# A change to a kernel

A Trainium2 kernel in raw Bass. Each change is traced through the code before it is run; then its result is given, and at the end why.

## The reference

~~~python
import numpy as np
import jax
import jax.numpy as jnp
def _softmax(x, axis=-1):
    return jax.nn.softmax(x, axis=axis)
def _gelu(x):
    return jax.nn.gelu(x, approximate=True)
def _silu(x):
    return jax.nn.silu(x)
def _sigmoid(x):
    return jax.nn.sigmoid(x)
def _layernorm(x, axis=-1, eps=1e-05):
    m = jnp.mean(x, axis=axis, keepdims=True)
    v = jnp.var(x, axis=axis, keepdims=True)
    return (x - m) / jnp.sqrt(v + eps)
def _scatter_add(tgt, idx, src, axis=0):
    return tgt.at[idx].add(src)
def _segment_sum(src, seg, n):
    return jax.ops.segment_sum(src, seg, n)
kernel_name = 'mk_conv_attn_hybrid_d2_conv_nchw512_r2_15d6fb'
def setup_inputs(seed: int=0):
    np.random.seed(seed)
    _w = jnp.asarray
    def _rec_inputs():
        import jax
        import jax.numpy as jnp
        _gk = jax.random.key(seed)
        x = 7.22e-05 + 1 * jax.random.normal(jax.random.fold_in(_gk, 1), (4, 256, 32, 32), jnp.float32)
        return x
    x = _rec_inputs()
    def _L0_conv_setup():
        import jax, jax.numpy as jnp
        import numpy as np
        B, C, H, W = (4, 256, 32, 32)
        RED = 8
        MID = C // RED
        key = jax.random.key(seed)
        ks = jax.random.split(key, 7)
        s = 0.02
        return {'x': jax.random.normal(ks[0], (B, C, H, W), dtype=jnp.float32), 'Wq': jax.random.normal(ks[1], (MID, C), dtype=jnp.float32) * s, 'bq': jnp.zeros((MID,), dtype=jnp.float32), 'Wk': jax.random.normal(ks[2], (MID, C), dtype=jnp.float32) * s, 'bk': jnp.zeros((MID,), dtype=jnp.float32), 'Wv': jax.random.normal(ks[3], (C, C), dtype=jnp.float32) * s, 'bv': jnp.zeros((C,), dtype=jnp.float32), 'alpha': jnp.ones((1,), dtype=jnp.float32)}
    _L0_conv_all = _L0_conv_setup()
    _L0_conv_in = {k: v for k, v in _L0_conv_all.items() if k in ('Wq', 'bq', 'Wk', 'bk', 'Wv', 'bv', 'alpha')}
    del _L0_conv_all
    def _L1_attn_setup():
        import jax, jax.numpy as jnp
        import numpy as np
        key = jax.random.key(seed)
        k1, k2 = jax.random.split(key)
        x = jax.random.normal(k1, (4, 1024, 256), dtype=jnp.float32)
        proxy = jax.random.normal(k2, (16, 256), dtype=jnp.float32)
        return {'x': x, 'proxy': proxy}
    _L1_attn_all = _L1_attn_setup()
    _L1_attn_in = {k: v for k, v in _L1_attn_all.items() if k in ('proxy',)}
    del _L1_attn_all
    def _L1_ffn_setup():
        import jax, jax.numpy as jnp
        import numpy as np
        E = 8
        TOP_K = 2
        H = 256
        DFF = 1024
        B, S = (4, 1024)
        key = jax.random.key(seed)
        k0, k1, k2, k3 = jax.random.split(key, 4)
        return {'hidden_states': jax.random.normal(k0, (B, S, H), jnp.float32), 'gate_w': jax.random.normal(k1, (E, H), jnp.float32) * 0.01, 'w1': jax.random.normal(k2, (E, H, DFF), jnp.float32) * (1.0 / np.sqrt(H)), 'b1': jnp.zeros((E, DFF), jnp.float32), 'w2': jax.random.normal(k3, (E, DFF, H), jnp.float32) * (1.0 / np.sqrt(DFF)), 'b2': jnp.zeros((E, H), jnp.float32)}
    _L1_ffn_all = _L1_ffn_setup()
    _L1_ffn_in = {k: v for k, v in _L1_ffn_all.items() if k in ('gate_w', 'w1', 'b1', 'w2', 'b2')}
    del _L1_ffn_all
    return {'x': x, 'L0_conv_Wq': _L0_conv_in['Wq'], 'L0_conv_bq': _L0_conv_in['bq'], 'L0_conv_Wk': _L0_conv_in['Wk'], 'L0_conv_bk': _L0_conv_in['bk'], 'L0_conv_Wv': _L0_conv_in['Wv'], 'L0_conv_bv': _L0_conv_in['bv'], 'L0_conv_alpha': _L0_conv_in['alpha'], 'L1_attn_proxy': _L1_attn_in['proxy'], 'L1_ffn_gate_w': _L1_ffn_in['gate_w'], 'L1_ffn_w1': _L1_ffn_in['w1'], 'L1_ffn_b1': _L1_ffn_in['b1'], 'L1_ffn_w2': _L1_ffn_in['w2'], 'L1_ffn_b2': _L1_ffn_in['b2']}
def reference(x, L0_conv_Wq, L0_conv_bq, L0_conv_Wk, L0_conv_bk, L0_conv_Wv, L0_conv_bv, L0_conv_alpha, L1_attn_proxy, L1_ffn_gate_w, L1_ffn_w1, L1_ffn_b1, L1_ffn_w2, L1_ffn_b2):
    import jax
    import jax.numpy as jnp
    def _L0_conv_ref(x, Wq, bq, Wk, bk, Wv, bv, alpha):
        import jax, jax.numpy as jnp
        import numpy as np
        B, C, H, W = (4, 256, 32, 32)
        RED = 8
        MID = C // RED
        b, c, h, w = x.shape
        n = h * w
        xf = x.reshape(b, c, n)
        q = jnp.einsum('mc,bcn->bmn', Wq, xf) + bq[None, :, None]
        k = jnp.einsum('mc,bcn->bmn', Wk, xf) + bk[None, :, None]
        v = jnp.einsum('oc,bcn->bon', Wv, xf) + bv[None, :, None]
        energy = jnp.einsum('bmi,bmj->bij', q, k)
        wmat = jax.nn.softmax(energy, axis=-1)
        y = jnp.einsum('bcj,bij->bci', v, wmat)
        y = y.reshape(b, c, h, w)
        return alpha[0] * y + x
    def _L1_attn_ref(x, proxy):
        import jax, jax.numpy as jnp
        import numpy as np
        num_proxies = proxy.shape[0]
        prods = jnp.einsum('pd,bsd->bps', proxy, x)
        y = jnp.cumsum(prods[..., None] * x[:, None, :, :], axis=2)
        w = jax.nn.softmax(prods / jnp.sqrt(jnp.float32(num_proxies)), axis=1)
        out = jnp.einsum('bps,bpsd->bsd', w, y)
        return out
    def _L1_ffn_ref(hidden_states, gate_w, w1, b1, w2, b2):
        import jax, jax.numpy as jnp
        import numpy as np
        E = 8
        TOP_K = 2
        H = 256
        DFF = 1024
        B, S = (4, 1024)
        b, s, h = hidden_states.shape
        flat = hidden_states.reshape(-1, h)
        logits = flat @ gate_w.T
        top_vals, top_idx = jax.lax.top_k(logits, TOP_K)
        top_w = jax.nn.softmax(top_vals, axis=-1)
        combine = jnp.sum(jax.nn.one_hot(top_idx, E, dtype=flat.dtype) * top_w[..., None], axis=1)
        out = jnp.zeros_like(flat)
        for e in range(E):
            hdn = jax.nn.gelu(flat @ w1[e] + b1[e])
            out = out + combine[:, e:e + 1] * (hdn @ w2[e] + b2[e])
        return out.reshape(b, s, h)
    def _gn(v, G=32, eps=1e-05):
        B_, C_, H_, W_ = v.shape
        g = v.reshape(B_, G, C_ // G, H_, W_)
        m = jnp.mean(g, axis=(2, 3, 4), keepdims=True)
        s = jnp.var(g, axis=(2, 3, 4), keepdims=True)
        return ((g - m) / jnp.sqrt(s + eps)).reshape(v.shape)
    def _ln_c(v, eps=1e-06):
        m = jnp.mean(v, axis=1, keepdims=True)
        s = jnp.var(v, axis=1, keepdims=True)
        return (v - m) / jnp.sqrt(s + eps)
    def _ln_t(v, eps=1e-05):
        m = jnp.mean(v, axis=-1, keepdims=True)
        s = jnp.var(v, axis=-1, keepdims=True)
        return (v - m) / jnp.sqrt(s + eps)
    def _to_tokens(v):
        B_, C_, H_, W_ = v.shape
        return v.reshape(B_, C_, H_ * W_).transpose(0, 2, 1)
    def _from_tokens(t, like):
        B_, C_, H_, W_ = like.shape
        return t.transpose(0, 2, 1).reshape(B_, C_, H_, W_)
    x = _L0_conv_ref(x, L0_conv_Wq, L0_conv_bq, L0_conv_Wk, L0_conv_bk, L0_conv_Wv, L0_conv_bv, L0_conv_alpha)
    t = _to_tokens(x)
    t = t + _L1_attn_ref(_ln_t(t), L1_attn_proxy)
    t = t + _L1_ffn_ref(_ln_t(t), L1_ffn_gate_w, L1_ffn_w1, L1_ffn_b1, L1_ffn_w2, L1_ffn_b2)
    x = _from_tokens(t, x)
    return x
_drawn_inputs = setup_inputs
def setup_inputs(seed=0):
    import zlib
    import numpy as np
    out = dict(_drawn_inputs(seed))
    spreads = {'L0_conv_bq': (0.0, 0.8),
     'L0_conv_bk': (0.0, 0.8),
     'L0_conv_bv': (0.0, 0.1),
     'L1_ffn_b1': (0.0, 0.8),
     'L1_ffn_b2': (0.0, 0.8)}
    factors = {'L1_ffn_gate_w': 8.0, 'L1_ffn_w1': 8.0, 'L1_ffn_w2': 8.0}
    for name, (base, spread) in spreads.items():
        noise = np.random.default_rng([zlib.crc32(name.encode()), seed]).standard_normal(out[name].shape)
        drawn = base * np.exp(spread * noise) if base else spread * noise
        out[name] = jnp.asarray(drawn.astype(out[name].dtype))
    for name, factor in factors.items():
        out[name] = (out[name] * factor).astype(out[name].dtype)
    return out
~~~

## The kernel

This version passes the check below. Parts that the changes do not touch are left out, as marked.

~~~python
from contextlib import ExitStack
import concourse.bass as bass
from concourse import mybir
from concourse.alu_op_type import AluOpType as ALU
F32 = mybir.dt.float32
F32R = mybir.dt.float32r
BF16 = mybir.dt.bfloat16
I32 = mybir.dt.int32
U32 = mybir.dt.uint32
ACT = mybir.ActivationFunctionType
AX = mybir.AxisListType
P = 128
B, C, N = 4, 256, 1024
KT = C // P
IT = N // P
NT = B * IT
TOK = B * N
MID = 32
HALF = 512
NP = 16
# ... lines 21 to 28 stand in the diff
LN_EPS = 1e-5
# ... lines 30 to 35 stand in the diff
def mm3(eng, out, lhs, rhs, first, last):
    (lh, ll), (rh, rl) = lhs, rhs
    eng.matmul(out, ll, rh, start=first, stop=False)
    eng.matmul(out, lh, rl, start=False, stop=False)
    return eng.matmul(out, lh, rh, start=False, stop=last)
class Fixed:
    def __init__(self, keep):
        self.proxy, self.gate = keep("proxy", [P, KT, NP]), keep("gate", [P, KT, E])
        self.causal = keep("causal", [P, P])
        self.before = keep("before", [P, P], BF16)
# ... lines 46 to 52 left out
class Norm:
    def __init__(self, keep, sem, name, fixed):
# ... lines 55 to 57 left out
        self.stat_d, self.mv_d, self.var_d, self.std_d, self.shift_d, self.done = (
            sem(name + "_" + n) for n in ("stats", "mean_var", "var", "inv_std", "shift", "applied"))
# ... lines 60 to 68 left out
    def scale_and_shift(self, pool, c):
# ... lines 70 to 73 left out
        pool.tensor_tensor(inv_std, self.mv[:, :, 1], self.fixed.eps[:, :], ALU.add).then_inc(self.var_d, 1)
# ... lines 75 to 77 left out
        pool.tensor_tensor(shift, shift, inv_std, ALU.mult).then_inc(self.shift_d, 1)
# ... lines 79 to 86 left out
def build(nc, x_ch, x_tok, wqk3, bqk3, wv_t, bv, alpha, proxy_t, gate_t, w1, b1_t, w2, b2, out):
    wsplit = nc.dram_tensor("wsplit", [E, P, WROW], F32, kind="Internal").ap()
    normed = nc.dram_tensor("normed", [TOK + P, C], F32, kind="Internal").ap()
    places = nc.dram_tensor("places", [SLOTS, 2], I32, kind="Internal").ap()
    with ExitStack() as outer:
        def sem(name):
            return outer.enter_context(nc.semaphore(name))
# ... lines 94 to 96 left out
        wbuf = keep("wbuf", [P, 2, WROW], F32R)
        ident = keep("ident", [P, P])
# ... lines 99 to 105 left out
        tabs = keep("tabs", [P, 6, TILES], I32)
        bias1, bias2 = keep("bias1", [P, E, FT]), keep("bias2", [P, E, C])
        stage_b(nc, sem, tok, ident, fixed, xn, norm1, record_out, tabs, bias1, bias2, normed, places, b1_t, b2, out)
        stage_c(nc, sem, wbuf, ident, tabs, bias1, bias2, wsplit, normed, places, out)
def stage_a(nc, sem, tok, wbuf, ident, fixed, xraw, xn, norm1, record_out, wsplit, normed, places, proxy_t, gate_t,
            x_ch, x_tok, wqk3, bqk3, wv_t, bv, alpha, w1, w2):
    with ExitStack() as ctx:
        def sb(name, shape, dt=F32):
            return ctx.enter_context(nc.sbuf_tensor(name, shape, dt))
# ... lines 115 to 134 left out
        wqk_in, consts, x_in, tok_in = sem("a_wqk_in"), sem("a_consts"), sem("a_x_in"), sem("a_tok_in")
        ident0, ident_ok, wsm_hi, wsm_ok = sem("a_ident0"), sem("a_ident"), sem("a_wsm_hi"), sem("a_wsm")
        x_hi, x_split = sem("a_x_hi"), sem("a_x_split")
        qk_mm, qk_full, qk_hi, qk_ok = sem("a_qk_mm"), sem("a_qk_full"), sem("a_qk_hi"), sem("a_qk_ok")
        v_mm, v_full, v_hi, v_ok = sem("a_v_mm"), sem("a_v_full"), sem("a_v_hi"), sem("a_v_ok")
        scored, maxed, exped = sem("a_scored"), sem("a_maxed"), sem("a_exped")
        turned, pt_hi, pt_ok = sem("a_turned"), sem("a_pt_hi"), sem("a_pt_ok")
        recip, scaled = sem("a_recip"), sem("a_scaled")
        summed, added = sem("a_summed"), sem("a_added")
        set0, norm_set, padding_ok = sem("a_set0"), sem("a_norm_set"), sem("a_padding")
        routing_in = sem("a_routing_in")
        w_in, w_hi, w_lo = [sem("a_w1_in"), sem("a_w2_in")], sem("a_w_hi"), sem("a_w_lo")
        w_out = [[sem(f"a_w{part + 1}_out{par}") for part in range(2)] for par in range(2)]
# ... lines 148 to 153 left out
        def _(sp):
# ... lines 155 to 160 left out
            sp.wait_ge(x_in, 16)
            sp.wait_ge(consts, 64)
            sp.dma_start(tok[:, :, :], x_tok.rearrange("(g p) c -> p g c", p=P)).then_inc(tok_in, 16)
            sp.dma_start(fixed.proxy[:, :, :], proxy_t.rearrange("(k p) n -> p k n", p=P)).then_inc(routing_in, 16)
            sp.dma_start(fixed.gate[:, :, :], gate_t.rearrange("(k p) n -> p k n", p=P)).then_inc(routing_in, 16)
            def load(e, part):
                src = (w1, w2)[part][bass.ds(e, 1)].rearrange("a (k p) f -> p (a k) f", p=P)
                dst = wraw[:, part].rearrange("p (k f) -> p k f", k=(KT, FT)[part])
                sp.dma_start(dst, src).then_inc(w_in[part], 16)
            def store(i, par, part):
                at = slice(part * W2AT, (part + 1) * W2AT)
                sp.dma_start(wsplit[bass.ds(i + 2, 1)].rearrange("a p w -> (a p) w")[:, at],
                             wbuf[:, par, at].bitcast(F32)).then_inc(w_out[par][part], 16)
            load(2, 0)
            load(2, 1)
            with sp.Fori(0, E // 2 - 1) as h:
                for par in range(2):
                    for part in range(2):
                        wait_apart(sp, w_lo, done((h * 2 + par) * 2 + part))
                        load((h * 2 + (par + 3)) % E, part)
                        store(h * 2 + par, par, part)
            for part in range(2):
                wait_apart(sp, w_lo, done((E - 2) * 2 + part))
                load(1, part)
            for s in w_out[0] + w_out[1]:
                sp.wait_ge(s, 16 * (E // 2))
            sp.wait_ge(routing_in, 32)
        @block.gpsimd
        def _(pool):
            pool.sem_inc(w_lo, CREDIT)
            for s in (v_ok, norm1.var_d, norm1.std_d, norm1.shift_d):
                pool.sem_inc(s, CREDIT)
            for s in w_out[0] + w_out[1]:
                pool.sem_inc(s, 16)
            pool.memset(ident[:, :], 0.0).then_inc(ident0, 1)
            pool.wait_ge(ident0, 1)
            pool.affine_select(out=ident[:, :], in_=ident[:, :], compare_op=ALU.not_equal, fill=1.0,
                               base=0, pattern=[[-1, P]], channel_multiplier=1).then_inc(ident_ok, 1)
            pool.memset(fixed.causal[:, :], 1.0).then_inc(set0, 1)
            pool.memset(fixed.before[:, :], 1.0).then_inc(set0, 1)
# ... lines 201 to 224 left out
            pool.dma_start(normed[TOK:TOK + P, :], zero_row[:, :]).then_inc(record_out[1], 16)
            def image(b, more):
                for ch in range(4):
                    pool.wait_ge(v_hi, done(b * 4 + ch))
                    pool.tensor_tensor(vl[:, 2 * ch:2 * ch + 2, :], vf[:, ch % 2].rearrange("p (j c) -> p j c", j=2),
                                       vh[:, 2 * ch:2 * ch + 2, :].bitcast(F32), ALU.subtract).then_inc(v_ok, 1)
                for par in range(2):
                    for part in range(2):
                        if more and (par, part) == (0, 1):
                            pool.wait_ge(x_hi, b + 3)
                            pool.tensor_tensor(xl[:, :, :], xraw[:, :, :], xh[:, :, :].bitcast(F32),
                                               ALU.subtract).then_inc(x_split, 1)
                        pool.wait_ge(w_hi, (b * 4 + (par * 2 + part + 1)) * 2)
                        at, n = part * W2AT, W2AT // 2
                        pool.tensor_tensor(wbuf[:, par, at + n:at + 2 * n], wraw[:, part],
                                           wbuf[:, par, at:at + n].bitcast(F32), ALU.subtract).then_inc(w_lo, 1)
# ... lines 241 to 247 left out
        def _(act):
# ... lines 249 to 253 left out
            def whole_qk(b, kind):
                act.wait_ge(qk_mm, done(b * 2 + kind))
                act.wait_ge(turned, done(b * IT - 2 + kind))
                act.activation(qkf[:, kind], (ps_sc, ps_pt[0])[kind][0:3 * MID, :], ACT.Identity,
                               bias=bqk[:, kind:kind + 1]).then_inc(qk_full, 1)
            def image(b, more):
# ... lines 260 to 275 left out
                def weights_high(it):
                    par, part, half = it // 4, it // 2 % 2, it % 2
# ... lines 278 to 280 left out
                    at, n = part * W2AT, W2AT // 4
# ... lines 282 to 322 left out
        def _(dve):
# ... lines 324 to 336 left out
            def stack(b, kind):
# ... lines 338 to 341 left out
                at = slice(MID, 2 * MID) if kind == 0 else slice(2 * MID, 3 * MID)
# ... lines 343 to 394 left out
        def _(pe):
# ... lines 396 to 399 left out
            def project_qk(b, kind):
# ... lines 401 to 406 left out
                for n in range(N // HALF):
                    cols = slice(n * HALF, (n + 1) * HALF)
# ... lines 409 to 412 left out
            def image(b, more):
                pe.wait_ge(pt_ok, done(b * IT - 1))
                def project_v(ch):
# ... lines 416 to 418 left out
                    for j in range(2):
                        rows = slice((2 * ch + j) * P, (2 * ch + j + 1) * P)
# ... lines 421 to 424 left out
                def score(it):
# ... lines 426 to 429 left out
                    for n in range(N // HALF):
                        cols = slice(n * HALF, (n + 1) * HALF)
# ... lines 432 to 470 left out
def stage_b(nc, sem, tok, ident, fixed, xn, norm1, record_out, tabs, bias1, bias2, normed, places, b1_t, b2, out):
    with ExitStack() as ctx:
        def sb(name, shape, dt=F32):
            return ctx.enter_context(nc.sbuf_tensor(name, shape, dt))
        def ps(name, shape):
            return ctx.enter_context(nc.psum_tensor(name, shape, F32))
# ... lines 477 to 499 left out
        count_i, tiles_i = sb("count_i", [P, E], I32), sb("tiles_i", [P, E], I32)
        n_tiles, ends = sb("n_tiles", [P, E]), sb("ends", [P, E])
        past, picked = sb("past", [P, TILES, E]), sb("picked", [P, TILES, E])
        passed, starts, first = sb("passed", [P, TILES]), sb("starts", [P, TILES]), sb("first", [P, TILES])
        expert, expert_i = sb("expert", [P, TILES]), sb("expert_i", [P, TILES], I32)
# ... lines 505 to 512 left out
        ps_count = ps_small[:, 0:E]
# ... lines 514 to 531 left out
        def steps(eng, body):
            for i in range(-2, 1):
                body(i, i % 2)
            with eng.Fori(0, CH // 2 - 2) as k:
                for j in range(2):
                    body(k * 2 + (1 + j), 1 - j)
            for i in range(CH - 3, CH + 1):
                body(i, i % 2)
# ... lines 540 to 543 left out
        def _(sp):
# ... lines 545 to 547 left out
            def body(i, par):
# ... lines 549 to 561 left out
        def _(pool):
            for s in (norm2.var_d, norm2.std_d, norm2.shift_d):
                pool.sem_inc(s, CREDIT)
            def scatter(c, par):
                wait_apart(pool, record_d, done(c))
                for k, b in [(k, b) for k in range(2) for b in range(B)]:
                    pool.indirect_dma_start(
                        out=places, out_offset=bass.IndirectOffsetOnAxis(ap=place[:, par, k, b:b + 1], axis=0),
                        in_=record[:, par, k, b, :], in_offset=None).then_inc(record_out[par], 16)
            def body(i, par):
# ... lines 572 to 584 left out
        def _(act):
# ... lines 586 to 595 left out
            def body(i, par):
# ... lines 597 to 623 left out
        def _(dve):
# ... lines 625 to 671 left out
            def mark(c):
# ... lines 673 to 675 left out
                for k in range(2):
                    last = dve.tensor_tensor(hot[:, k], fixed.expert_id[:, :].unsqueeze(1).to_broadcast([P, B, E]),
# ... lines 678 to 682 left out
                dve.tensor_tensor(chose[:, :, :], hot[:, 0], hot[:, 1], ALU.add).then_inc(chose_d, 1)
            def find_places(c, par):
                dve.wait_ge(rank_mm, done(c))
                dve.tensor_tensor(rank[:, :, :], ps_rank.rearrange("p (b e) -> p b e", b=B),
                                  fixed.place0[:, :].unsqueeze(1).to_broadcast([P, B, E]), ALU.add).then_inc(rank_d, 1)
                dve.wait_ge(rank_d, done(c))
                for k in range(2):
                    last = dve.tensor_tensor(hot_rank[:, k], hot[:, k], rank[:, :, :], ALU.mult)
                last.then_inc(hotrank_d, 1)
                dve.tensor_reduce(newly[:, :], chose[:, :, :].rearrange("p b e -> p e b"), AX.X, ALU.add).then_inc(newly_d, 1)
                dve.wait_ge(newly_d, done(c))
                dve.tensor_tensor(counts_m[:, :], counts_m[:, :], newly[:, :], ALU.add).then_inc(count_d, 1)
                dve.wait_ge(gexp_d, done(c))
                dve.tensor_scalar(gap_den[:, :], gap_exp[:, :], 1.0, None, ALU.add).then_inc(den_d, 1)
                dve.wait_ge(hotrank_d, done(c))
                dve.tensor_reduce(place_f[:, :, :], hot_rank[:, :, :, :], AX.X, ALU.add).then_inc(placef_d, 1)
# ... lines 699 to 707 left out
                dve.wait_ge(place_d, c * 2 + (CREDIT + 2))
                dve.tensor_scalar(fixed.token_id[:, :], fixed.token_id[:, :], float(P), None, ALU.add).then_inc(tokid_d, 1)
                dve.tensor_tensor(record[:, par, 1, :, 1].bitcast(F32), gap_exp[:, :], record[:, par, 0, :, 1].bitcast(F32),
                                  ALU.mult).then_inc(record_d, 1)
                dve.wait_ge(tokid_d, done(c))
            def body(i, par):
# ... lines 714 to 732 left out
            def make_table():
                n = 0
                def then(instruction):
                    nonlocal n
                    n += 1
                    instruction.then_inc(table_step, 1)
                    dve.wait_ge(table_step, n)
# ... lines 740 to 747 stand in the diff
                then(dve.tensor_tensor(past[:, :, :], fixed.tile_id[:, :].unsqueeze(2).to_broadcast([P, TILES, E]),
                                       per_tile(ends[:, :]), ALU.is_ge))
                then(dve.tensor_reduce(passed[:, :], past[:, :, :], AX.X, ALU.add))
# ... lines 751 to 757 stand in the diff
                dve.tensor_scalar(tabs[:, T_NEXT, :], expert[:, :], 1.0, float(E - 1), ALU.add, ALU.min)
                dve.memset(tabs[:, T_FIRST, 0:1], 0)
                dve.tensor_tensor(first[:, 1:TILES], expert[:, 1:TILES], expert[:, 0:TILES - 1], ALU.is_gt)
                then(dve.tensor_copy(expert_i[:, :], expert[:, :]))
                dve.tensor_scalar(tabs[:, T_BUFFER, :], expert_i[:, :], 1, None, ALU.bitwise_and)
                then(dve.scalar_tensor_tensor(out=tabs[:, T_FIRST, 1:TILES], in0=expert[:, 1:TILES], scalar=float(E - 1),
                                              in1=first[:, 1:TILES], op0=ALU.is_lt, op1=ALU.mult))
# ... lines 765 to 768 left out
        def _(pe):
            for s in (t1_mm, prod_mm, pw_mm, a_mm, state_mm, out_mm, t2_mm, logit_mm, rank_mm):
                pe.sem_inc(s, CREDIT)
# ... lines 772 to 803 left out
            def turn_products(c, par):
                pe.wait_ge(pw_d, done(c))
                pe.wait_ge(state_d, done(c - 1))
                for j, src in enumerate((prod[:, par], prod_w)):
                    for b in range(B):
                        at = (j * B + b) * P
# ... lines 810 to 823 left out
            def body(i, par):
# ... lines 825 to 856 left out
            pe.matmul(ps_count, fixed.ones[:, :], counts_m[:, :], start=True, stop=True).then_inc(counted, 1)
T_EXPERT, T_PLACE, T_FIRST, T_NEXT, T_BUFFER, T_TOTAL = range(6)
def stage_c(nc, sem, wbuf, ident, tabs, bias1, bias2, wsplit, normed, places, out):
    with ExitStack() as ctx:
        def sb(name, shape, dt=F32):
            return ctx.enter_context(nc.sbuf_tensor(name, shape, dt))
# ... lines 863 to 889 stand in the diff
                start = lo + SLOT
                loops = (hi - 1 - AHEAD - start) // SLOT
                for u in range(lo, start):
                    body(u, u % SLOT)
                with eng.Fori(0, loops) as k:
                    for i in range(SLOT):
                        body(k * SLOT + (start + i), (start + i) % SLOT)
                u = start + loops * SLOT
            for u in range(u, end + 1):
                body(u, u % SLOT)
        def within(u, lo, hi):
            return not isinstance(u, int) or lo <= u < hi
        def all_tiles(eng, run):
            run(0, USUAL)
            with eng.If(entry(eng, T_TOTAL, 0, TILES) > USUAL):
                run(USUAL, TILES)
        def later(u, step):
            return not isinstance(u, int) or u >= step
        def entry(eng, row, u, top):
            return eng.value_load(tabs[0:1, row, bass.ds(u, 1)], min_val=0, max_val=top)
        def before(u, slot):
            return u // SLOT if isinstance(u, int) else (u - slot) // SLOT
        block = ctx.enter_context(nc.Block())
# ... lines 913 to 946 stand in the diff
                    sp.wait_ge(record_in, (TILES - AHEAD) * 16)
            all_tiles(sp, run)
        @block.gpsimd
        def _(pool):
            for s in (from_d, to_d):
# ... lines 952 to 1117 stand in the diff
           L1_attn_proxy, L1_ffn_gate_w, L1_ffn_w1, L1_ffn_b1, L1_ffn_w2, L1_ffn_b2):
    import numpy as np
    import concourse.bacc as bacc
    from concourse.bass_utils import run_bass_kernel_spmd
    flat = np.asarray(x).reshape(B, C, N)
    wq, wk, wv = (np.asarray(w) for w in (L0_conv_Wq, L0_conv_Wk, L0_conv_Wv))
    laid = {
# ... lines 1125 to 1148 left out
~~~

## The check

Each version is built for the chip and then run in the instruction-level simulator with its race detector on. The run must end, and the outputs must be finite and agree with the reference within bounds. A version can fail by a data race, a semaphore race, a deadlock, NaN or inf, wrong values, a read of memory that it has not written, or a refusal by the build. The simulator fills memory that was never written with NaN and refuses most reads of bytes that still belong to an earlier tile.

## Change 1, to the kernel above

~~~diff
--- before.py
+++ after.py
@@ -21,8 +21,10 @@
 E, F = 8, 1024
 FT = F // P
 CAP = TOK
-TILES = 2 * TOK // P + E - 1
-USUAL = 2 * TOK // P + E // 2
+PAIR = 2 * P
+TILES = 2 * TOK // PAIR + E - 1
+USUAL = 2 * TOK // PAIR + E // 2
+QUARTERS = 4
 SLOTS = -(-(E * CAP + E * P) // (P * P)) * P * P
 WROW = 2 * KT * F + 2 * FT * C
 W2AT = 2 * KT * F
@@ -30,6 +32,8 @@
 CREDIT = 2
 def done(i):
     return i + (CREDIT + 1)
+def quarter(u, q):
+    return u * QUARTERS + (q + 1 + QUARTERS)
 def wait_apart(eng, sem, value):
     eng.wait_ge(sem, value)
     eng.nop(nofuse=True)
@@ -740,8 +744,8 @@
                 def per_tile(x):
                     return x.unsqueeze(1).to_broadcast([P, TILES, E])
                 dve.wait_ge(counted, 1)
-                then(dve.tensor_scalar(count_i[:, :], ps_count, float(P - 1), None, ALU.add))
-                then(dve.tensor_scalar(tiles_i[:, :], count_i[:, :], P.bit_length() - 1, None, ALU.arith_shift_right))
+                then(dve.tensor_scalar(count_i[:, :], ps_count, float(PAIR - 1), None, ALU.add))
+                then(dve.tensor_scalar(tiles_i[:, :], count_i[:, :], PAIR.bit_length() - 1, None, ALU.arith_shift_right))
                 then(dve.tensor_scalar(n_tiles[:, :], tiles_i[:, :], 1.0, None, ALU.max))
                 then(dve.tensor_tensor_scan(ends[:, :], fixed.ones[:, 0:E], n_tiles[:, :], 0.0, ALU.mult, ALU.add))
                 dve.tensor_copy(tabs[:, T_TOTAL, 0:1], ends[:, E - 1:E])
@@ -751,7 +755,7 @@
                 then(dve.tensor_tensor(picked[:, :, :], past[:, :, :], per_tile(n_tiles[:, :]), ALU.mult))
                 then(dve.tensor_reduce(starts[:, :], picked[:, :, :], AX.X, ALU.add))
                 then(dve.tensor_tensor(starts[:, :], fixed.tile_id[:, :], starts[:, :], ALU.subtract))
-                then(dve.scalar_tensor_tensor(out=tabs[:, T_PLACE, :], in0=passed[:, :], scalar=float(CAP // P),
+                then(dve.scalar_tensor_tensor(out=tabs[:, T_PLACE, :], in0=passed[:, :], scalar=float(CAP // PAIR),
                                               in1=starts[:, :], op0=ALU.mult, op1=ALU.add))
                 then(dve.tensor_scalar(expert[:, :], passed[:, :], float(E - 1), None, ALU.min))
                 dve.tensor_copy(tabs[:, T_EXPERT, :], expert[:, :])
@@ -863,27 +867,24 @@
         def ps(name, shape):
             return ctx.enter_context(nc.psum_tensor(name, shape, F32))
         SLOT = 4
-        records = sb("records", [P, TILES, 2], I32)
-        from_row, to_row = sb("from_row", [P, SLOT], I32), sb("to_row", [P, 2], I32)
-        x = sb("x_rows", [P, SLOT, C])
-        xth, xtl = sb("xth", [P, 2, KT, P], F32R), sb("xtl", [P, 2, KT, P], F32R)
-        h = sb("h", [P, F])
-        hb = sb("hb", [P, FT, P])
-        g = sb("g", [P, FT, P])
-        gh, gl = sb("gh", [P, 2, FT, P], F32R), sb("gl", [P, 2, FT, P], F32R)
-        yb, y = sb("yb", [P, C]), sb("y", [P, 2, C])
-        ps_x = ps("ps_x", [P, KT * P])
-        ps_h = ps("ps_h", [P, F])
-        ps_ht = ps("ps_ht", [P, F])
+        records = sb("records", [P, TILES, 2, 2], I32)
+        from_row, to_row = sb("from_row", [P, SLOT, 2], I32), sb("to_row", [P, 2], I32)
+        x = sb("x_rows", [P, SLOT, 2, C])
+        xth, xtl = sb("xth", [P, KT, PAIR], F32R), sb("xtl", [P, KT, PAIR], F32R)
+        g = sb("g", [P, FT, PAIR])
+        gh, gl = sb("gh", [P, FT, PAIR], F32R), sb("gl", [P, FT, PAIR], F32R)
+        yb, y = sb("yb", [P, 2, C]), sb("y", [P, 2, C])
+        ps_x = ps("ps_x", [P, KT, PAIR])
+        ps_h = ps("ps_h", [P, FT, PAIR])
         ps_y = [ps(f"ps_y{i}", [P, HALF]) for i in range(2)]
         opening_records, first_records, record_in = sem("c_opening_records"), sem("c_first_records"), sem("c_record_in")
         w_in = [sem("c_w1_in"), sem("c_w2_in")]
         x_in = [sem(f"c_x_in{i}") for i in range(SLOT)]
         y_out, from_d, to_d = sem("c_y_out"), sem("c_from_row"), sem("c_to_row")
-        xt_mm, h_mm, ht_mm, y_mm = sem("c_xt_mm"), sem("c_h_mm"), sem("c_ht_mm"), sem("c_y_mm")
-        xh_d, h_d, g_d = sem("c_x_high"), sem("c_h"), sem("c_g")
-        xl_d, hb_d, gh_d, gl_d, yb_d, y_d = (sem("c_" + n) for n in ("x_low", "hb", "g_high", "g_low", "yb", "y"))
-        AHEAD, LEAD = 8, 5
+        xt_mm, h_mm, y_mm = sem("c_xt_mm"), sem("c_h_mm"), sem("c_y_mm")
+        xh_d, g_d = sem("c_x_high"), sem("c_g")
+        xl_d, gh_d, gl_d, yb_d, y_d = (sem("c_" + n) for n in ("x_low", "g_high", "g_low", "yb", "y"))
+        AHEAD, LEAD = 6, 3
         def steps(eng, body, lo, hi, end):
             u = lo
             if hi == USUAL:
@@ -913,34 +914,38 @@
         @block.sync
         def _(sp):
             def load_record(u, loaded):
-                at = entry(sp, T_PLACE, u, SLOTS // P - 1)
-                sp.dma_start(records[:, bass.ds(u, 1), :].rearrange("p a r -> p (a r)"),
-                             places.rearrange("(t p) r -> t p r", p=P)[bass.ds(at, 1)].rearrange("a p r -> (a p) r")
-                             ).then_inc(loaded, 16)
-            def load_weights(part, expert, buffer, cond=None):
-                at = slice(part * W2AT, (part + 1) * W2AT)
-                sp.dma_start(wbuf[:, bass.ds(buffer, 1), at].rearrange("p a w -> p (a w)").bitcast(F32),
-                             wsplit[bass.ds(expert, 1)].rearrange("a p w -> (a p) w")[:, at],
-                             **({} if cond is None else {"cond": cond})).then_inc(w_in[part], 16)
+                at = entry(sp, T_PLACE, u, SLOTS // PAIR - 1)
+                sp.dma_start(records[:, bass.ds(u, 1), :, :].rearrange("p a h r -> p (a h) r"),
+                             places.rearrange("(t h p) r -> t p h r", h=2, p=P)[bass.ds(at, 1)].rearrange(
+                                 "a p h r -> (a p) h r")).then_inc(loaded, 16)
+            def load_w1(u, par):
+                expert = entry(sp, T_EXPERT, u, E - 1)
+                wait_apart(sp, h_mm, quarter(u - 2, QUARTERS - 1))
+                if later(u, 2):
+                    wait_apart(sp, w_in[0], (u - 1) * 16)
+                sp.dma_start(wbuf[:, par, 0:W2AT].bitcast(F32),
+                             wsplit[bass.ds(expert, 1)].rearrange("a p w -> (a p) w")[:, 0:W2AT]).then_inc(w_in[0], 16)
+            def load_w2(u):
+                first = entry(sp, T_FIRST, u, 1)
+                nxt = entry(sp, T_NEXT, u, E - 1)
+                buffer = entry(sp, T_BUFFER, u, 1)
+                wait_apart(sp, y_mm, done(u - 1))
+                if later(u, 1):
+                    wait_apart(sp, w_in[1], u * 16)
+                sp.dma_start(wbuf[:, bass.ds(1 - buffer, 1), W2AT:].rearrange("p a w -> p (a w)").bitcast(F32),
+                             wsplit[bass.ds(nxt, 1)].rearrange("a p w -> (a p) w")[:, W2AT:], cond=first).then_inc(w_in[1], 16)
             for u in range(AHEAD):
-                load_record(u, opening_records if u < 2 else first_records)
+                load_record(u, opening_records if u < 1 else first_records)
             def run(lo, hi):
                 def body(u, slot):
                     if lo == 0 and within(u + AHEAD, AHEAD, TILES):
                         if later(u, 1):
                             wait_apart(sp, record_in, u * 16)
                         load_record(u + AHEAD, record_in)
-                    for part, used in enumerate((h_mm, y_mm)):
-                        t = u - 2 * part
-                        if within(t, max(lo - 1, 0), hi - 1):
-                            first = entry(sp, T_FIRST, t, 1)
-                            nxt = entry(sp, T_NEXT, t, E - 1)
-                            buffer = entry(sp, T_BUFFER, t, 1)
-                            wait_apart(sp, used, done(t - 1))
-                            if later(t, 1):
-                                wait_apart(sp, w_in[part], t * 16)
-                            load_weights(part, nxt, 1 - buffer, cond=first)
-                steps(sp, body, max(lo - 1, 0), hi, hi)
+                    if within(u, max(lo - 1, 0), hi - 1):
+                        load_w1(u + 1, (slot + 1) % 2)
+                        load_w2(u)
+                steps(sp, body, max(lo - 1, 0), hi, hi - 2)
                 for part in range(2):
                     sp.wait_ge(w_in[part], (hi - 1) * 16)
                 if lo == 0:
@@ -952,166 +957,165 @@
                 pool.sem_inc(s, CREDIT)
             def gather(u, slot):
                 if later(u, SLOT):
-                    wait_apart(pool, x_in[slot], before(u, slot) * 16)
+                    wait_apart(pool, x_in[slot], before(u, slot) * 32)
                 if later(u, AHEAD):
                     wait_apart(pool, record_in, (u - (AHEAD - 1)) * 16)
-                pool.tensor_copy(from_row[:, slot:slot + 1], records[:, bass.ds(u, 1), 0]).then_inc(from_d, 1)
+                pool.tensor_copy(from_row[:, slot], records[:, bass.ds(u, 1), :, 0].rearrange("p a h -> p (a h)")
+                                 ).then_inc(from_d, 1)
                 if later(u, SLOT):
                     wait_apart(pool, xt_mm, done(u - SLOT))
                 wait_apart(pool, from_d, done(u))
-                pool.indirect_dma_start(out=x[:, slot, :], out_offset=None, in_=normed,
-                                        in_offset=bass.IndirectOffsetOnAxis(ap=from_row[:, slot:slot + 1], axis=0)
-                                        ).then_inc(x_in[slot], 16)
-            def scatter(u, par):
+                for half in range(2):
+                    pool.indirect_dma_start(out=x[:, slot, half, :], out_offset=None, in_=normed,
+                                            in_offset=bass.IndirectOffsetOnAxis(ap=from_row[:, slot, half:half + 1], axis=0)
+                                            ).then_inc(x_in[slot], 16)
+            def scatter_half(u, half):
+                wait_apart(pool, y_d, u * 2 + (half + 1 + CREDIT))
+                pool.indirect_dma_start(out=out, out_offset=bass.IndirectOffsetOnAxis(ap=to_row[:, half:half + 1], axis=0),
+                                        in_=y[:, half, :], in_offset=None, compute_op=ALU.add).then_inc(y_out, 16)
+            def scatter_first(u):
                 if later(u, 1):
-                    wait_apart(pool, y_out, u * 16)
-                pool.tensor_copy(to_row[:, par:par + 1], records[:, bass.ds(u, 1), 0]).then_inc(to_d, 1)
-                wait_apart(pool, y_d, done(u))
+                    wait_apart(pool, y_out, u * 32)
+                pool.tensor_copy(to_row[:, :], records[:, bass.ds(u, 1), :, 0].rearrange("p a h -> p (a h)")).then_inc(to_d, 1)
                 wait_apart(pool, to_d, done(u))
-                pool.indirect_dma_start(out=out, out_offset=bass.IndirectOffsetOnAxis(ap=to_row[:, par:par + 1], axis=0),
-                                        in_=y[:, par, :], in_offset=None, compute_op=ALU.add).then_inc(y_out, 16)
+                scatter_half(u, 0)
+            def scatter_second(u):
+                wait_apart(pool, y_out, u * 32 + 16)
+                scatter_half(u, 1)
             def run(lo, hi):
                 def body(u, slot):
+                    if within(u - 1, lo, hi):
+                        scatter_first(u - 1)
                     if within(u + LEAD, lo, hi):
                         gather(u + LEAD, (slot + LEAD) % SLOT)
-                    if within(u - 2, lo, hi):
-                        scatter(u - 2, slot % 2)
+                    if within(u - 1, lo, hi):
+                        scatter_second(u - 1)
                 for u in range(lo, min(lo + LEAD, hi)):
-                    if u == 2:
-                        wait_apart(pool, first_records, (AHEAD - 2) * 16)
+                    if u == 1:
+                        wait_apart(pool, first_records, (AHEAD - 1) * 16)
                     gather(u, u % SLOT)
-                steps(pool, body, lo, hi, hi + 1)
-                pool.wait_ge(y_out, hi * 16)
-            pool.wait_ge(opening_records, 32)
+                steps(pool, body, lo, hi, hi)
+                pool.wait_ge(y_out, hi * 32)
+            pool.wait_ge(opening_records, 16)
             all_tiles(pool, run)
         @block.scalar
         def _(act):
-            for s in (xh_d, h_d, g_d):
-                act.sem_inc(s, CREDIT)
-            def x_high(u, par):
+            act.sem_inc(xh_d, CREDIT)
+            act.sem_inc(g_d, QUARTERS)
+            def x_high(u):
                 act.wait_ge(xt_mm, done(u))
-                act.wait_ge(h_mm, done(u - 2))
-                act.activation(xth[:, par], ps_x[:, :].rearrange("p (k t) -> p k t", k=KT), ACT.Copy).then_inc(xh_d, 1)
+                act.wait_ge(h_mm, quarter(u - 1, QUARTERS - 1))
+                act.activation(xth[:, :, :], ps_x[:, :, :], ACT.Copy).then_inc(xh_d, 1)
+            def gelu(u):
+                e = entry(act, T_EXPERT, u, E - 1)
+                for q in range(QUARTERS):
+                    act.wait_ge(h_mm, quarter(u, q))
+                    act.wait_ge(gl_d, quarter(u - 1, q))
+                    for f in (2 * q, 2 * q + 1):
+                        last = act.activation(g[:, f, :], ps_h[:, f, :], ACT.Gelu_apprx_tanh,
+                                              bias=bias1[:, bass.ds(e, 1), f:f + 1].rearrange("p a f -> p (a f)"))
+                    last.then_inc(g_d, 1)
             def run(lo, hi):
                 def body(u, slot):
-                    par = slot % 2
-                    if within(u, lo, hi):
-                        act.wait_ge(h_mm, done(u))
-                        act.wait_ge(ht_mm, done(u - 1))
-                        act.activation(h[:, :], ps_h[:, :], ACT.Copy).then_inc(h_d, 1)
-                    if within(u + 2, lo, hi):
-                        x_high(u + 2, par)
-                    if within(u, lo, hi):
-                        act.wait_ge(hb_d, done(u))
-                        act.wait_ge(gl_d, done(u - 1))
-                        act.activation(g[:, :, :], hb[:, :, :], ACT.Gelu_apprx_tanh).then_inc(g_d, 1)
-                x_high(lo, lo % 2)
-                x_high(lo + 1, (lo + 1) % 2)
+                    gelu(u)
+                    if within(u + 1, lo, hi):
+                        x_high(u + 1)
+                x_high(lo)
                 steps(act, body, lo, hi, hi - 1)
             all_tiles(act, run)
         @block.vector
         def _(dve):
-            for s in (xl_d, hb_d, gh_d, gl_d, yb_d, y_d):
+            for s in (xl_d, yb_d, y_d):
                 dve.sem_inc(s, CREDIT)
-            def x_low(u, par):
+            for s in (gh_d, gl_d):
+                dve.sem_inc(s, QUARTERS)
+            def x_low(u):
                 dve.wait_ge(xh_d, done(u))
-                dve.tensor_tensor(xtl[:, par], ps_x[:, :].rearrange("p (k t) -> p k t", k=KT), xth[:, par].bitcast(F32),
-                                  ALU.subtract).then_inc(xl_d, 1)
-            def result(u, par):
+                dve.tensor_tensor(xtl[:, :, :], ps_x[:, :, :], xth[:, :, :].bitcast(F32), ALU.subtract).then_inc(xl_d, 1)
+            def result(u):
                 e = entry(dve, T_EXPERT, u, E - 1)
                 dve.wait_ge(y_mm, done(u))
-                dve.wait_ge(y_d, done(u - 1))
-                dve.tensor_tensor(yb[:, :], ps_y[par][:, 0:C], bias2[:, bass.ds(e, 1), :].rearrange("p a c -> p (a c)"),
-                                  ALU.add).then_inc(yb_d, 1)
-                if later(u, 2):
-                    dve.wait_ge(y_out, (u - 1) * 16)
-                dve.wait_ge(yb_d, done(u))
-                share = records[:, bass.ds(u, 1), 1].bitcast(F32)
-                dve.tensor_scalar(y[:, par, :], yb[:, :], share, None, ALU.mult).then_inc(y_d, 1)
+                dve.wait_ge(y_d, u * 2 + CREDIT)
+                for half in range(2):
+                    dve.tensor_tensor(yb[:, half], ps_y[half][:, 0:C], bias2[:, bass.ds(e, 1), :].rearrange("p a c -> p (a c)"),
+                                      ALU.add).then_inc(yb_d, 1)
+                for half in range(2):
+                    if later(u, 1):
+                        dve.wait_ge(y_out, (u - 1) * 32 + (half + 1) * 16)
+                    dve.wait_ge(yb_d, u * 2 + (half + 1 + CREDIT))
+                    share = records[:, bass.ds(u, 1), half, 1].bitcast(F32)
+                    dve.tensor_scalar(y[:, half, :], yb[:, half], share, None, ALU.mult).then_inc(y_d, 1)
+            def split_g(u):
+                dve.wait_ge(y_mm, done(u - 1))
+                for q in range(QUARTERS):
+                    fs = slice(2 * q, 2 * q + 2)
+                    dve.wait_ge(g_d, quarter(u, q))
+                    dve.tensor_copy(gh[:, fs], g[:, fs]).then_inc(gh_d, 1)
+                    dve.wait_ge(gh_d, quarter(u, q))
+                    dve.tensor_tensor(gl[:, fs], g[:, fs], gh[:, fs].bitcast(F32), ALU.subtract).then_inc(gl_d, 1)
             def run(lo, hi):
                 def body(u, slot):
-                    par = slot % 2
-                    if within(u - 2, lo, hi):
-                        result(u - 2, par)
+                    if within(u - 1, lo, hi):
+                        result(u - 1)
                     if within(u, lo, hi):
-                        e = entry(dve, T_EXPERT, u, E - 1)
-                        dve.wait_ge(ht_mm, done(u))
-                        dve.wait_ge(g_d, done(u - 1))
-                        bias = bias1[:, bass.ds(e, 1), :].rearrange("p a f -> p (a f)").unsqueeze(2).to_broadcast([P, FT, P])
-                        dve.tensor_tensor(hb[:, :, :], ps_ht[:, :].rearrange("p (f t) -> p f t", f=FT), bias,
-                                          ALU.add).then_inc(hb_d, 1)
-                    if within(u + 2, lo, hi):
-                        x_low(u + 2, par)
-                    if within(u, lo, hi):
-                        dve.wait_ge(g_d, done(u))
-                        dve.wait_ge(y_mm, done(u - 2))
-                        dve.tensor_copy(gh[:, par], g[:, :, :]).then_inc(gh_d, 1)
-                        dve.wait_ge(gh_d, done(u))
-                        dve.tensor_tensor(gl[:, par], g[:, :, :], gh[:, par].bitcast(F32), ALU.subtract).then_inc(gl_d, 1)
-                x_low(lo, lo % 2)
-                x_low(lo + 1, (lo + 1) % 2)
+                        split_g(u)
+                    if within(u + 1, lo, hi):
+                        x_low(u + 1)
+                x_low(lo)
                 if lo == 0:
-                    dve.wait_ge(opening_records, 32)
-                    dve.wait_ge(first_records, (AHEAD - 2) * 16)
-                steps(dve, body, lo, hi, hi + 1)
+                    dve.wait_ge(opening_records, 16)
+                    dve.wait_ge(first_records, (AHEAD - 1) * 16)
+                steps(dve, body, lo, hi, hi)
             all_tiles(dve, run)
         @block.tensor
         def _(pe):
-            for s in (xt_mm, h_mm, ht_mm, y_mm):
+            for s in (xt_mm, y_mm):
                 pe.sem_inc(s, CREDIT)
+            pe.sem_inc(h_mm, QUARTERS)
             def turn_x(u, slot):
-                pe.wait_ge(x_in[slot], (before(u, slot) + 1) * 16)
+                pe.wait_ge(x_in[slot], (before(u, slot) + 1) * 32)
                 pe.wait_ge(xl_d, done(u - 1))
-                for k in range(KT):
-                    last = pe.transpose(ps_x[:, k * P:(k + 1) * P], x[:, slot, k * P:(k + 1) * P], ident[:, :])
+                for half in range(2):
+                    for k in range(KT):
+                        last = pe.transpose(ps_x[:, k, half * P:(half + 1) * P], x[:, slot, half, k * P:(k + 1) * P], ident[:, :])
                 last.then_inc(xt_mm, 1)
-            def weights(u, part):
-                buffer = entry(pe, T_BUFFER, u, 1)
-                both = wbuf[:, bass.ds(buffer, 1), part * W2AT:(part + 1) * W2AT].rearrange("p a w -> p (a w)")
-                rows = (KT, FT)[part]
+            def high_and_low(both, rows):
                 return [both[:, i * W2AT // 2:(i + 1) * W2AT // 2].rearrange("p (k n) -> p k n", k=rows) for i in range(2)]
             def layer1(u, par):
-                wh, wl = weights(u, 0)
+                wh, wl = high_and_low(wbuf[:, par, 0:W2AT], KT)
                 if later(u, 1):
                     pe.wait_ge(w_in[0], u * 16)
                 pe.wait_ge(xl_d, done(u))
-                pe.wait_ge(h_d, done(u - 1))
-                for n in range(F // HALF):
-                    cols = slice(n * HALF, (n + 1) * HALF)
-                    for k in range(KT):
-                        last = mm3(pe, ps_h[:, cols], (xth[:, par, k], xtl[:, par, k]), (wh[:, k, cols], wl[:, k, cols]),
-                                   k == 0, k == KT - 1)
-                last.then_inc(h_mm, 1)
-            def turn_h(u):
-                pe.wait_ge(h_d, done(u))
-                pe.wait_ge(hb_d, done(u - 1))
-                for f in range(FT):
-                    last = pe.transpose(ps_ht[:, f * P:(f + 1) * P], h[:, f * P:(f + 1) * P], ident[:, :])
-                last.then_inc(ht_mm, 1)
-            def layer2(u, par):
-                wh, wl = weights(u, 1)
+                for q in range(QUARTERS):
+                    pe.wait_ge(g_d, quarter(u - 1, q))
+                    for f in (2 * q, 2 * q + 1):
+                        cols = slice(f * P, (f + 1) * P)
+                        for k in range(KT):
+                            last = mm3(pe, ps_h[:, f, :], (wh[:, k, cols], wl[:, k, cols]), (xth[:, k], xtl[:, k]),
+                                       k == 0, k == KT - 1)
+                    last.then_inc(h_mm, 1)
+            def layer2(u):
+                buffer = entry(pe, T_BUFFER, u, 1)
+                wh, wl = high_and_low(wbuf[:, bass.ds(buffer, 1), W2AT:].rearrange("p a w -> p (a w)"), FT)
                 if later(u, 1):
                     pe.wait_ge(w_in[1], u * 16)
-                pe.wait_ge(gl_d, done(u))
-                pe.wait_ge(yb_d, done(u - 2))
+                pe.wait_ge(yb_d, u * 2 + CREDIT)
                 for f in range(FT):
-                    last = mm3(pe, ps_y[par][:, 0:C], (gh[:, par, f], gl[:, par, f]), (wh[:, f], wl[:, f]),
-                               f == 0, f == FT - 1)
+                    if f % 2 == 0:
+                        pe.wait_ge(gl_d, quarter(u, f // 2))
+                    for half in range(2):
+                        rows = slice(half * P, (half + 1) * P)
+                        last = mm3(pe, ps_y[half][:, 0:C], (gh[:, f, rows], gl[:, f, rows]), (wh[:, f], wl[:, f]),
+                                   f == 0, f == FT - 1)
                 last.then_inc(y_mm, 1)
             def run(lo, hi):
                 def body(u, slot):
-                    par = slot % 2
-                    if within(u, lo, hi):
-                        layer1(u, par)
-                    if within(u - 2, lo, hi):
-                        layer2(u - 2, par)
-                    if within(u, lo, hi):
-                        turn_h(u)
-                    if within(u + 2, lo, hi):
-                        turn_x(u + 2, (slot + 2) % SLOT)
+                    layer1(u, slot % 2)
+                    if within(u + 1, lo, hi):
+                        turn_x(u + 1, (slot + 1) % SLOT)
+                    layer2(u)
                 turn_x(lo, lo % SLOT)
-                turn_x(lo + 1, (lo + 1) % SLOT)
-                steps(pe, body, lo, hi, hi + 1)
+                steps(pe, body, lo, hi, hi - 1)
             all_tiles(pe, run)
 INPUTS = ["x_ch", "x_tok", "wqk3", "bqk3", "wv_t", "bv", "alpha", "proxy_t", "gate_t", "w1", "b1_t", "w2", "b2"]
 def kernel(x, L0_conv_Wq, L0_conv_bq, L0_conv_Wk, L0_conv_bk, L0_conv_Wv, L0_conv_bv, L0_conv_alpha,
~~~

### Trace

1. Hunks in order.
- Constants: `PAIR` = 256, `TILES` = 32+7 = 39, `USUAL` = 32+4 = 36, `QUARTERS`, and `quarter(u, q)` = 4u+q+5.
- Table: counts round up to pairs, and `T_PLACE` uses `CAP // PAIR` = 16.
- Stage C buffers: `h`, `hb`, `ps_ht` go, and `x`, `g`, `yb`, `records`, `ps_x`, `ps_h` change shape. `h_d`, `hb_d`, `ht_mm` go, with `AHEAD` 6 and `LEAD` 3.
- SP: `load_w1` every tile into `wbuf[:, par, 0:W2AT]`, `load_w2` under `cond=first`.
- Pool: two gathers and two scatters per tile.
- ACT: `gelu` straight from `ps_h` with bias.
- DVE: `split_g` by quarters, `result` by halves.
- PE: `layer1` writes transposed output, and `turn_h` goes.

2. Table. With `PAIR.bit_length() - 1` = 8, (count+255)>>8 gives pair tiles. The place is 16·expert + index, in units of 256 rows, so an expert's region still starts at expert·4096. `SLOTS` = 49152, so the top place is 191; the last use is about 128 plus a small index. The padding records come from left-out lines. Nothing here goes out of range.

3. PSUM. `ps_x` is 2·256·4 = 2048 bytes, one bank. `ps_h` is 8·256·4 = 8192 bytes, four banks. The two `ps_y` make two, so seven banks in all. Quarter q is f = 2q and 2q+1, exactly bank q. Does the second f's `start` hurt the first? The Trainium skill's PSUM page says the first matmul clears bits over the bank, not data, and f = 2q is finished after its k loop. The finished sum survives.

4. `ps_h` and `g` handshakes. `g_d` and `h_mm` start at 4. At u = 0, `quarter(-1, q)` = q+1, at most 4, so it passes. At u = 10, q = 2 PE waits `g_d` for 4·9+2+5 = 43, reached after 39 real increments, which are the activations through tile 9 quarter 2. ACT waits `gl_d` for the same count before rewriting `g`, and DVE's `gl` follows `gh` through `gh_d`. `split_g` waits `y_mm` done(u-1) before overwriting `gh` and `gl`. These are ordered.

5. `xth` and `xtl` are now single. `x_high(u)` waits `h_mm` quarter(u-1, 3), so `layer1(u-1)` has read both; `x_low(u)` follows `xh_d`. `turn_x(u+1)` waits `xl_d` done(u) before rewriting `ps_x`. Closed.

6. Pool. `x_in[slot]` rises by 32 per tile, and consumers wait only for the full 32, so two DMAs sharing it are harmless. `scatter_second` waits `y_out` u·32+16, so the two accumulating scatters never overlap. `result` waits `(u - 1) * 32 + (half + 1) * 16` before rewriting `y[:, half]`, and `y_d` is u·2+half+3 with a credit of 2. For u = 6 `gather` waits `record_in` 16, which is the first later record. The counts agree.

7. Operands and space. The new matmul has lhs [128,128] and rhs [128,256] with output [128,256], legal. The ACT bias is a [P,1] column, and the f partition matches `bias1`. Space: `x` +4 KiB, `g` +4 KiB, `yb` +1 KiB, `h` and `hb` −8 KiB, so about 1.1 KiB of growth. No refusal shows.

8. Progress. PE runs `layer1(u)`, `turn_x(u+1)`, `layer2(u)`; ACT runs `gelu(u)`, `x_high(u+1)`; DVE runs `result(u-1)`, `split_g(u)`, `x_low(u+1)`. Each wait points to an earlier body or an earlier item on the producer. `layer1(u)` needs `w_in[0]` 16u: SP has issued load u in body u-1. The last loads end at hi-1, matching `(hi - 1) * 16`. No cycle.

9. The moved weight read. Previously a load happened only when `T_FIRST` was 1, and it read `T_NEXT`. `T_FIRST` of tile 0 is memset to 0, so the first load came at the first tile of expert 1 and fetched expert 2. Now `load_w1(u)` reads `wsplit[T_EXPERT[u]]` with no `cond`. Who writes `wsplit[0]` and `wsplit[1]`?

10. Stage A order: `load(2, …)` first, then `load((h * 2 + (par + 3)) % E, part)` for h = 0..2, giving experts 3,4,5,6,7,0, and at last `load(1, part)`. `store(h * 2 + par, …)` runs for i = 0..5 and writes `wsplit[i + 2]`, rows 2 to 7. Splits 6 and 7, which are experts 0 and 1, remain in `wbuf` par 0 and par 1 with no store. The closing wait confirms it: each `w_out` needs 16·4 = 64, made of the pool's credit of 16 plus three stores of 16. A fourth store is not accounted for. No hunk touches stage A.

11. First trips. Tile 0 uses `wbuf[:, 0]` as stage A left it: correct. SP body u = 0 calls `load_w1(1, 1)`: `quarter(-1, 3)` = 4 is met by credit, and the DMA reads `wsplit[T_EXPERT[1]]`. With about 1024 rows per expert tile 1 belongs to expert 0. If expert 0 had one tile, it would be expert 1. Either row has no writer. The read also replaces the good expert-1 split in `wbuf[:, 1]`. `load_w1(2)` repeats this for buffer 0.

12. Could `cond` or a wait avert it? `load_w1` has no `cond`, and no wait can supply absent bytes. `load_w2` stays under `first`, where `T_NEXT` is at least 2, so its reads are of written rows. The unwritten row is filled with NaN.

13. Forecast. Semaphores, banks and shapes hold up. The certain fault, on every schedule, is the DMA of DRAM rows of `wsplit` that nobody wrote, at tile 1. It is met as a read of unwritten memory, with NaN in the values as the alternative face of the same fault.

Verdict before the run: it reads memory that it has not written, or goes out of bounds (chance of passing: 4 in 100).

### Result

The version produced NaN or inf.

~~~text
NonfiniteError: wsplit has 524288 nan elements, 100%
~~~

## Trying a fix

Steps 9 to 11 found this fault: `load_w1` reads rows 0 and 1 of `wsplit`, which stage A never stores. The message's 524288 NaN elements are one such read, P * W2AT = 128 * 4096, at 100% because the whole first part of the row is unwritten. A repair can store both first parts.

~~~diff
--- before.py
+++ after.py
@@ -187,6 +187,10 @@
                 wait_apart(sp, w_lo, done((E - 2) * 2 + part))
                 load(1, part)
-            for s in w_out[0] + w_out[1]:
-                sp.wait_ge(s, 16 * (E // 2))
+            for par in range(2):
+                wait_apart(sp, w_lo, done((E - 2 + par) * 2))
+                store(par - 2, par, 0)
+            for par in range(2):
+                sp.wait_ge(w_out[par][0], 16 * (E // 2 + 1))
+                sp.wait_ge(w_out[par][1], 16 * (E // 2))
             sp.wait_ge(routing_in, 32)
         @block.gpsimd
~~~

`store(-2, 0, 0)` and `store(-1, 1, 0)` write rows 0 and 1 once `w_lo` reaches 15 and 17, after both last loads are issued, so no wait closes a cycle. Each first-part `w_out` then ends at 16 + 4 * 16 = 80, which SP awaits. Second parts of these rows stay unread, since `T_NEXT` is at least 2 where `T_FIRST` is 1. The risks are the unprinted `w_out` waits and a stage C fault that the NaN hid; both look small. Chance of passing: 85 in 100.

The patched version passed the check.

The pass confirms that storing the w1 parts of `wsplit` rows 0 and 1 suffices; it was not run on a chip. The patch cures the fault and keeps every hunk of the change. It adds two stores to stage A, and SP awaits both. The guessed risks, unprinted `w_out` waits and a hidden stage C fault, did not show. Row 1 is read on every routing, since each expert gets at least one tile; row 0 is read only if expert 0 has a second tile, which the kernel has to allow for.

## Why change 1 failed

The rule comes from the code: each `wsplit` row that an unconditional load can name needs a writer, and `load_w1` can name the row of every expert that has a tile after tile 0.

The old kernel was protected by `cond=first` with `T_NEXT`, which is at least 2 whenever `first` is 1. The first weights of experts 0 and 1 were used straight from `wbuf`.

A chip would be harmed (not run): leftover DRAM bytes would replace good weights in `wbuf`.

The trace in hindsight. The forecast found the right fault, though its verdict named a read of unwritten memory and the check reported NaN or inf, the face that step 13 gave second. Steps 9 to 11 decided it.

Step 7's "about 1.1 KiB of growth" holds for stage C's own buffers: the listed ones give 1 KiB, `records` 56 bytes and `from_row` 16. It leaves out that the kept `tabs` falls from 71 to 39 columns, 768 bytes, which brings the net of these down to 328 bytes. That there is no refusal for space stands either way.

Step 2 left the padding records to left-out lines, and step 11's "about 1024 rows per expert" is a guess at the routing. The patched version changes none of the handshakes of steps 4 to 8, so its pass bears those out in the simulator.

To carry over. When a conditional prefetch becomes an unconditional load per tile, list which rows of the scratch DRAM tensor the producer stores and compare them with every index the new load can take, including rows that formerly lived only in the on-chip buffer.
